# Normalisation of the next even batch moved from the Scalar to the Vector engine, split across the loop edge, with plain rotation of the output PSUM banks and an offset output counter

A Trainium2 kernel in raw Bass, reviewed for correctness before it was run.

## The reference

~~~python
import numpy as np
import jax
import jax.numpy as jnp
def _softmax(x, axis=-1):
    return jax.nn.softmax(x, axis=axis)
def _gelu(x):
    return jax.nn.gelu(x, approximate=True)
def _silu(x):
    return jax.nn.silu(x)
def _sigmoid(x):
    return jax.nn.sigmoid(x)
def _layernorm(x, axis=-1, eps=1e-05):
    m = jnp.mean(x, axis=axis, keepdims=True)
    v = jnp.var(x, axis=axis, keepdims=True)
    return (x - m) / jnp.sqrt(v + eps)
def _scatter_add(tgt, idx, src, axis=0):
    return tgt.at[idx].add(src)
def _segment_sum(src, seg, n):
    return jax.ops.segment_sum(src, seg, n)
kernel_name = 'mk_prb_d1_jaxref_r4_c64dc7'
def setup_inputs(seed: int=0):
    np.random.seed(seed)
    _w = jnp.asarray
    def _L0_attn_setup():
        import jax, jax.numpy as jnp
        import numpy as np
        DIM = 256
        EPS = 1e-05
        def _layernorm(x, w, b):
            mu = jnp.mean(x, axis=-1, keepdims=True)
            var = jnp.mean(jnp.square(x - mu), axis=-1, keepdims=True)
            return (x - mu) * jax.lax.rsqrt(var + EPS) * w + b
        key = jax.random.key(seed)
        ks = jax.random.split(key, 7)
        C = DIM
        x = jax.random.normal(ks[0], (4, 1024, C), dtype=jnp.float32)
        norm_w = jnp.ones((C,), dtype=jnp.float32)
        norm_b = jnp.zeros((C,), dtype=jnp.float32)
        s = 1.0 / np.sqrt(C)
        qkv_w = jax.random.uniform(ks[1], (3 * C, C), dtype=jnp.float32, minval=-s, maxval=s)
        qkv_b = jax.random.uniform(ks[2], (3 * C,), dtype=jnp.float32, minval=-s, maxval=s)
        proj_w = jax.random.uniform(ks[3], (C, C), dtype=jnp.float32, minval=-s, maxval=s)
        proj_b = jax.random.uniform(ks[4], (C,), dtype=jnp.float32, minval=-s, maxval=s)
        return {'x': x, 'norm_w': norm_w, 'norm_b': norm_b, 'qkv_w': qkv_w, 'qkv_b': qkv_b, 'proj_w': proj_w, 'proj_b': proj_b}
    _L0_attn_in = _L0_attn_setup()
    def _L0_ffn_setup():
        import jax, jax.numpy as jnp
        import numpy as np
        B, S, D, H, E = (8, 512, 256, 1024, 16)
        key = jax.random.key(seed)
        ks = jax.random.split(key, 4)
        sd = 1.0 / np.sqrt(D).astype(np.float32)
        sh = 1.0 / np.sqrt(H).astype(np.float32)
        return {'x': jax.random.normal(ks[0], (B, S, D), jnp.float32), 'Wg': jax.random.normal(ks[1], (D, E), jnp.float32) * sd, 'bg': jnp.zeros((E,), jnp.float32), 'W1': jax.random.normal(ks[2], (E, D, H), jnp.float32) * sd, 'b1': jnp.zeros((E, H), jnp.float32), 'W2': jax.random.normal(ks[3], (E, H, D), jnp.float32) * sh, 'b2': jnp.zeros((E, D), jnp.float32)}
    _L0_ffn_in = _L0_ffn_setup()
    _d = {'L0_attn_x': _L0_attn_in['x'], 'L0_attn_norm_w': _L0_attn_in['norm_w'], 'L0_attn_norm_b': _L0_attn_in['norm_b'], 'L0_attn_qkv_w': _L0_attn_in['qkv_w'], 'L0_attn_qkv_b': _L0_attn_in['qkv_b'], 'L0_attn_proj_w': _L0_attn_in['proj_w'], 'L0_attn_proj_b': _L0_attn_in['proj_b'], 'L0_ffn_Wg': _L0_ffn_in['Wg'], 'L0_ffn_bg': _L0_ffn_in['bg'], 'L0_ffn_W1': _L0_ffn_in['W1'], 'L0_ffn_b1': _L0_ffn_in['b1'], 'L0_ffn_W2': _L0_ffn_in['W2'], 'L0_ffn_b2': _L0_ffn_in['b2']}
    _x0 = _d['L0_attn_x']
    _d['L0_attn_x'] = jax.random.normal(jax.random.fold_in(jax.random.key(seed), 1), (4, 2048, 256), dtype=_x0.dtype)
    del _x0
    return _d
def reference(L0_attn_x, L0_attn_norm_w, L0_attn_norm_b, L0_attn_qkv_w, L0_attn_qkv_b, L0_attn_proj_w, L0_attn_proj_b, L0_ffn_Wg, L0_ffn_bg, L0_ffn_W1, L0_ffn_b1, L0_ffn_W2, L0_ffn_b2):
    def _L0_attn_ref(x, norm_w, norm_b, qkv_w, qkv_b, proj_w, proj_b):
        import jax, jax.numpy as jnp
        import numpy as np
        DIM = 256
        EPS = 1e-05
        def _layernorm(x, w, b):
            mu = jnp.mean(x, axis=-1, keepdims=True)
            var = jnp.mean(jnp.square(x - mu), axis=-1, keepdims=True)
            return (x - mu) * jax.lax.rsqrt(var + EPS) * w + b
        B, T, C = x.shape
        residual = x
        h = _layernorm(x, norm_w, norm_b)
        qkv = jnp.einsum('btc,oc->bto', h, qkv_w) + qkv_b
        q, k, v = (qkv[..., :C], qkv[..., C:2 * C], qkv[..., 2 * C:])
        attn = jnp.einsum('btc,bsc->bts', q, k) / jnp.sqrt(jnp.float32(C))
        o = jnp.einsum('bts,bsc->btc', attn, v)
        o = jnp.einsum('btc,oc->bto', o, proj_w) + proj_b
        return residual + o
    def _L0_ffn_ref(x, Wg, bg, W1, b1, W2, b2):
        import jax, jax.numpy as jnp
        import numpy as np
        B, S, D, H, E = (8, 512, 256, 1024, 16)
        d = x.shape[-1]
        xf = x.reshape(-1, d)
        n_tok = xf.shape[0]
        n_exp = Wg.shape[1]
        cap = -(-n_tok // n_exp)
        score = jax.nn.softmax(xf @ Wg + bg, axis=-1)
        gate = jnp.max(score, axis=-1)
        idx = jnp.argmax(score, axis=-1)
        onehot = jax.nn.one_hot(idx, n_exp, dtype=jnp.int32)
        pos = jnp.sum((jnp.cumsum(onehot, axis=0) - 1) * onehot, axis=-1)
        keep = pos < cap
        safe_pos = jnp.where(keep, pos, cap - 1)
        buf = jnp.zeros((n_exp, cap, d), x.dtype).at[idx, safe_pos].add(jnp.where(keep[:, None], xf, 0.0))
        h = jax.nn.relu(jnp.einsum('ecd,edh->ech', buf, W1) + b1[:, None, :])
        y = jnp.einsum('ech,ehd->ecd', h, W2) + b2[:, None, :]
        out = y[idx, safe_pos] * gate[:, None]
        out = jnp.where(keep[:, None], out, 0.0)
        return out.reshape(x.shape)
    x = L0_attn_x
    xn = _layernorm(x, axis=-1)
    x = x + _L0_attn_ref(xn, L0_attn_norm_w, L0_attn_norm_b, L0_attn_qkv_w, L0_attn_qkv_b, L0_attn_proj_w, L0_attn_proj_b) + _L0_ffn_ref(xn, L0_ffn_Wg, L0_ffn_bg, L0_ffn_W1, L0_ffn_b1, L0_ffn_W2, L0_ffn_b2)
    return x
_drawn_inputs = setup_inputs
def setup_inputs(seed=0):
    import zlib
    import numpy as np
    out = dict(_drawn_inputs(seed))
    spreads = {'L0_attn_norm_w': (1.0, 0.2),
     'L0_attn_norm_b': (0.0, 0.1),
     'L0_ffn_bg': (0.0, 0.8),
     'L0_ffn_b1': (0.0, 0.8),
     'L0_ffn_b2': (0.0, 2.0)}
    factors = {'L0_attn_proj_b': 50.537, 'L0_ffn_Wg': 6.164, 'L0_ffn_W1': 7.359, 'L0_ffn_W2': 6.08}
    for name, (base, spread) in spreads.items():
        noise = np.random.default_rng([zlib.crc32(name.encode()), seed]).standard_normal(out[name].shape)
        drawn = base * np.exp(spread * noise) if base else spread * noise
        out[name] = jnp.asarray(drawn.astype(out[name].dtype))
    for name, factor in factors.items():
        out[name] = (out[name] * factor).astype(out[name].dtype)
    return out
~~~

## The kernel before

This version passed the check below.

Parts that the change does not touch are left out, as marked.

~~~python
from contextlib import ExitStack
import concourse.bass as bass
from concourse import mybir
from concourse.alu_op_type import AluOpType as ALU
ACT = mybir.ActivationFunctionType
F32 = mybir.dt.float32
F32R = mybir.dt.float32r
U32 = mybir.dt.uint32
AX = mybir.AxisListType.X
P = 128
NB = 4
T = 2048
C = 256
KC = C // P
J = T // P
PAIRS = J // 2
E = 16
H = 1024
HC = H // P
NTOK = NB * T
CAP = -(-NTOK // E)
S = CAP // P
EPS = 1e-5
ZW = C + 2
SKIP = 2.0 * NTOK
PIECES = 4
HALVES = (slice(0, J // 2), slice(J // 2, J))
WARM_UP = 20
META = 4
def program(nc, x, norm_w, norm_b, qkv_w, qkv_b, proj_w, proj_b, Wg, bg, W1, b1, W2, b2, out):
    table = nc.dram_tensor("slot_records", (E * CAP, META), F32).ap()
# ... lines 32 to 35 left out
    with ExitStack() as ctx:
        def sb(name, shape, dt=F32, stack=None):
            return (stack or ctx).enter_context(nc.sbuf_tensor(name, shape, dt))
        def sem(name):
            return ctx.enter_context(nc.semaphore(name))
        def two(name, shape, dt=F32, stack=None):
            return [sb(f"{name}{q}", shape, dt, stack) for q in range(2)]
        bank = [ctx.enter_context(nc.psum_tensor(f"bank{n}", [P, 512], F32)) for n in range(8)]
        tr_ps, g_ps, lg_ps, o_ps = bank[0:2], bank[2:4], bank[4:6], bank[6:8]
        h_ps, y_ps, xt_ps = bank[0:4], bank[4:6], bank[6:8]
        def out_bank(q, k):
            return (o_ps + g_ps)[k % 2 if q == 1 and k >= 6 else k % 4]
        ident = sb("ident", [P, P])
        tri = sb("tri", [P, P])
        ones = sb("ones", [P, P])
        root1 = sb("root1", [P, 1])
        zeros = sb("zeros", [P, E * CAP * META // P])
        scan_mask = sb("scan_mask", [P, E, J])
        rev = sb("rev", [P, E])
        token1 = sb("token1", [P, NB * J])
        wqkv = sb("wqkv", [P, 6, ZW])
        wp = sb("wp", [P, KC, C])
# ... lines 58 to 63 left out
        AT = sb("AT", [P, KC, C + 1])
# ... lines 65 to 73 left out
        G = sb("G", [P, KC, C + 1])
        Tm = sb("Tm", [P, KC, C])
        Tlast = sb("Tlast", [P, C])
        M = two("M", [P, KC, C])
# ... lines 78 to 81 left out
        st = sb("st", [P, J, 6])
        s1 = sb("s1", [P, 8, J])
        stds = two("stds", [P, 2, J])
        var2 = two("var2", [P, 2, J])
        mean = two("mean", [P, J])
        rstd = two("rstd", [P, 2, J])
        s2 = two("s2", [P, J])
        rp1 = two("rp1", [P, J])
        nmr = two("nmr", [P, J])
        nmr2 = sb("nmr2", [P, J])
        L = sb("L", [P, J, E])
        D = sb("D", [P, J, E])
        Ex = sb("Ex", [P, J, E])
        key = sb("key", [P, J, E])
        onehot = sb("onehot", [P, E, J])
        count = sb("count", [P, E, J])
        posm = sb("posm", [P, E, J])
        r1 = sb("r1", [P, 8, J])
        total = two("total", [P, E])
# ... lines 101 to 143 left out
        w_lo_ready = sem("w_lo_ready")
        b1_loaded = sem("b1_loaded")
        setup_pe = sem("setup_pe")
        setup_dve = sem("setup_dve")
        setup_act = sem("setup_act")
        dve_chain = sem("dve_chain")
        ahead_chain = sem("ahead_chain")
        var_ready = sem("var_ready")
        std_ready = sem("std_ready")
        scales_ready = sem("scales_ready")
        z_ready = [sem(f"z_ready{q}") for q in range(2)]
        tr_done = sem("tr_done")
        zT_ready = sem("zT_ready")
        g_done = sem("g_done")
        g_saved = sem("g_saved")
        logits_done = sem("logits_done")
        shifted_ready = sem("shifted_ready")
        exp_ready = sem("exp_ready")
        count_ready = sem("count_ready")
# ... lines 163 to 197 left out
        def _(sp):
            def load_x(b, h):
                sp.dma_start(xs[b % 2][:, HALVES[h], :], xb[b, :, HALVES[h], :]).then_inc(x_loaded[b % 2][h], 16)
            sp.dma_start(wqkv[:, :, 0:C], qkv_w.rearrange("(k p) c -> p k c", p=P)).then_inc(fold_w_loaded, 16)
            sp.dma_start(nb_[:], norm_b.rearrange("(a c) -> a c", a=1).to_broadcast([P, C])).then_inc(fold_w_loaded, 16)
            sp.dma_start(nw[:], norm_w.rearrange("(a c) -> a c", a=1).to_broadcast([P, C])).then_inc(fold_w_loaded, 16)
            with nc.allow_non_contiguous_dma(reason="768 bias values, one by one on their partitions"):
                sp.dma_start(qkvb[:], qkv_b.rearrange("(k p) -> p k", p=P)).then_inc(fold_w_loaded, 16)
            sp.dma_start(wp[:], proj_w.rearrange("(k p) c -> p k c", p=P)).then_inc(proj_w_loaded, 16)
            load_x(0, 0)
            sp.dma_start(b1rows[:], b1.rearrange("e (k p) -> (e k) p", p=P)).then_inc(b1_loaded, 16)
            load_x(0, 1)
            sp.dma_start(wg[:], Wg.rearrange("(k p) e -> p k e", p=P)).then_inc(router_w_loaded, 16)
            sp.dma_start(bgb[:], bg.rearrange("(a e) -> a e", a=1).to_broadcast([P, E])).then_inc(router_w_loaded, 16)
            sp.dma_start(bp[:], proj_b.rearrange("(a c) -> a c", a=1).to_broadcast([P, C])).then_inc(router_w_loaded, 16)
            for h in range(2):
                load_x(1, h)
            sp.wait_ge(consts_made, 1)
            sp.dma_start(table.rearrange("(p r) m -> p (r m)", p=P), zeros[:]).then_inc(table_zeroed, 16)
            def load_weights(e):
                sp.dma_start(w1[:], W1[bass.ds(e, 1)].rearrange("a (k p) h -> p (a k) h", p=P)).then_inc(w1_loaded, 16)
                sp.dma_start(w2[:], W2[bass.ds(e, 1)].rearrange("a (k p) c -> p (a k) c", p=P)).then_inc(w2_loaded, 16)
            def load_bias(e, q):
                sp.dma_start(b2b[q][:], b2[bass.ds(e, 1)].to_broadcast([P, C])).then_inc(b2_loaded[q], 16)
            load_weights(0)
            load_bias(0, 0)
            load_bias(1, 1)
            for b in range(NB):
                for h in range(2):
                    sp.wait_ge(o_summed, PAIRS * b + PAIRS // 2 * (h + 1))
                    sp.dma_start(ob[b, :, HALVES[h], :], osb[b % 2][:, HALVES[h], :]).then_inc(o_stored[b % 2], 16)
                    if b + 2 < NB:
                        sp.wait_ge(meta_scattered[b % 2], 16 * J * (b // 2 + 1))
                        load_x(b + 2, h)
            sp.wait_ge(w_lo_ready, PIECES)
            load_weights(1)
            with sp.Fori(1, E // 2) as i:
                for q in range(2):
                    sp.wait_ge(w_lo_ready, PIECES * 2 * i + PIECES * q)
                    load_weights(2 * i + q)
                    sp.wait_ge(res_ready, 2 * i - 1 + q)
                    load_bias(2 * i + q, q)
            for q in range(2):
                sp.wait_ge(res_stored[q], E // 2 * S * 16)
        @block.gpsimd
        def _(pool):
# ... lines 244 to 248 left out
            nc.gpsimd.iota(rev[:], pattern=[[-1, E]], base=E, channel_multiplier=0,
                           allow_small_or_imprecise_dtypes=True).then_inc(consts_made, 1)
            nc.gpsimd.iota(token1[:], pattern=[[T, NB], [1, J]], base=1, channel_multiplier=J,
                           allow_small_or_imprecise_dtypes=True).then_inc(consts_made, 1)
            pool.wait_ge(consts_made, 7)
            nc.gpsimd.affine_select(out=ident[:], in_=ones[:], compare_op=ALU.is_equal, fill=0.0, base=0,
                                    pattern=[[-1, P]], channel_multiplier=1).then_inc(consts_made, 1)
            nc.gpsimd.affine_select(out=tri[:], in_=ones[:], compare_op=ALU.is_gt, fill=0.0, base=0,
                                    pattern=[[1, P]], channel_multiplier=-1).then_inc(consts_made, 1)
            nc.gpsimd.memset(scan_mask[:, :, 0:1], 0.0).then_inc(consts_made, 1)
            pool.wait_ge(table_zeroed, 16)
            for b in range(NB):
                pool.wait_ge(meta_ready, b + 1)
                for j in range(J):
                    nc.gpsimd.indirect_dma_start(
                        out=table, out_offset=bass.IndirectOffsetOnAxis(ap=dst[b % 2][:, j:j + 1], axis=0),
                        in_=meta[b % 2][:, j, :], in_offset=None, bounds_check=E * CAP - 1,
                        oob_is_err=False).then_inc(meta_scattered[b % 2], 16)
            for q in range(2):
                nc.gpsimd.memset(xg[q][:], 0.0).then_inc(idx_copied, 1)
            pool.wait_ge(rec_loaded, 16)
            slots = rec[:].rearrange("p (n m) -> p n m", m=META)
            nc.gpsimd.tensor_scalar(idf[:, 0, :], slots[:, :, 0], 0.0, SKIP, ALU.is_equal, ALU.mult).then_inc(ids_ready, 1)
            nc.gpsimd.tensor_scalar(idf[:, 1, :], slots[:, :, 0], 1.0, None, ALU.subtract).then_inc(ids_ready, 1)
            pool.wait_ge(ids_ready, 2)
            nc.gpsimd.tensor_tensor(idf[:, 2, :], idf[:, 0, :], idf[:, 1, :], ALU.add).then_inc(ids_ready, 1)
            pool.wait_ge(ids_ready, 3)
            nc.gpsimd.tensor_copy(ids[:], idf[:, 2, :]).then_inc(ids_ready, 1)
            pool.wait_ge(ids_ready, 4)
            copied = [2]
            passed = [0]
            def wait_for(semaphore, value, gates=0):
                pool.wait_ge(gate_passed, gates + passed[0])
                pool.wait_ge(semaphore, value)
                nc.gpsimd.tensor_tensor(gate[:], ones[:, 0:2], ones[:, 0:2], ALU.add).then_inc(gate_passed, 1)
                passed[0] += 1
            def take_index(to, e, base, gates):
# ... lines 286 to 288 left out
            def gather_x(e, q, base=0, gates=0):
                take_index(idx_x[q], e, base, gates)
                for s in range(S):
                    nc.gpsimd.indirect_dma_start(
                        out=xg[q][:, s, :], out_offset=None, in_=xrows,
                        in_offset=bass.IndirectOffsetOnAxis(ap=idx_x[q][:, s:s + 1], axis=0),
                        bounds_check=NTOK - 1, oob_is_err=False).then_inc(xg_loaded[q], 16)
            def gather_res(e, q, base=0, gates=0):
                take_index(idx_o[q], e, base, gates)
                for s in range(S):
                    nc.gpsimd.indirect_dma_start(
                        out=res[q][:, s, :], out_offset=None, in_=orows,
                        in_offset=bass.IndirectOffsetOnAxis(ap=idx_o[q][:, s:s + 1], axis=0),
                        bounds_check=NTOK - 1, oob_is_err=False).then_inc(res_loaded[q], 16)
            def scatter(q):
                for s in range(S):
                    nc.gpsimd.indirect_dma_start(
                        out=orows, out_offset=bass.IndirectOffsetOnAxis(ap=idx_o[q][:, s:s + 1], axis=0),
                        in_=res[q][:, s, :], in_offset=None, bounds_check=NTOK - 1,
                        oob_is_err=False).then_inc(res_stored[q], 16)
            gather_x(0, 0)
            gather_x(1, 1)
            pool.wait_ge(o_summed, NB * PAIRS)
            for q in range(2):
                pool.wait_ge(o_stored[q], NB // 2 * 32)
            for q in range(2):
                nc.gpsimd.memset(res[q][:], 0.0).then_inc(idx_copied, 1)
            copied[0] += 2
            for q in range(2):
                gather_res(q, q)
            with pool.Fori(0, E // 2 - 1) as i:
                base, gates = 4 * i, 10 * i
                for q in range(2):
# ... lines 322 to 328 left out
            for q in range(2):
                pool.wait_ge(res_ready, E - 1 + q)
                scatter(q)
        @block.tensor
        def _(pe):
# ... lines 334 to 389 left out
            def prefix(q, b):
                pe.wait_ge(count_ready, b + 1)
                mm(lg_ps[q][:, J * E:J * E + E], tri[:], count[:, :, J - 1], start=True, stop=False)
                mm(lg_ps[q][:, J * E:J * E + E], ones[:], total[q][:], start=False, stop=True).then_inc(prefix_done, 1)
            def chain_g(pb, b):
                pe.wait_ge(g_saved, b + 2)
# ... lines 396 to 410 left out
                        mm(pa[:, c * C:(c + 1) * C], AT[:, k, c * P:(c + 1) * P], Tm[:, k, :],
                           start=(k == 0), stop=(k == KC - 1))
                for k in range(KC):
                    last = mm(pb[:, 0:C], AT[:, k, C:C + 1].to_broadcast([P, P]), Tm[:, k, :],
                              start=(k == 0), stop=(k == KC - 1))
                last.then_inc(chain_done, 1)
            def out_pair(b, q, k):
                for u in range(2):
                    j = 2 * k + u
                    y = out_bank(q, k)[:, u * C:(u + 1) * C]
                    for c in range(KC):
                        mm(y, zT[q][:, c, j * P:(j + 1) * P], M[q][:, c, :], start=(c == 0), stop=False)
                    if k == 0 and u == 0:
                        pe.wait_ge(c_ready, b + 1)
                    last = mm(y, ones_r[:], c_parts[q][:], start=False, stop=True)
                last.then_inc(o_done, 1)
            with pe.Fori(0, NB // 2) as i:
                for q in range(2):
                    b = 2 * i + q
                    pe.wait_ge(z_ready[q], PAIRS * i + 1)
                    transposes(q, 0)
                    for k in range(PAIRS):
                        if k + 1 < PAIRS:
                            pe.wait_ge(z_ready[q], PAIRS * i + k + 2)
                            transposes(q, k + 1)
                        if k == 0:
                            pe.wait_ge(g_saved, b + 1)
                        gram(q, k)
                        pe.wait_ge(zT_ready, PAIRS * b + k + 1)
                        logits(q, k)
                        if q == 1:
                            if k == 0:
                                chain_g(o_ps[1], 2 * i)
                            if k == 1:
                                chain_t(o_ps[0], o_ps[1], 2 * i)
                            if k == 3:
                                prefix(0, 2 * i)
                            if k == 4:
                                chain_m(o_ps[0], o_ps[1], 2 * i)
                pe.wait_ge(chain_saved, 6 * i + 3)
                for k in range(PAIRS):
                    if k == 2:
                        pe.wait_ge(g_saved, 2 * i + 3)
                    if k >= 4:
                        pe.wait_ge(o_summed, PAIRS * 2 * i + k - 3)
                    out_pair(2 * i, 0, k)
                    if k == 0:
                        chain_g(tr_ps[1], 2 * i + 1)
                    if k == 2:
                        prefix(1, 2 * i + 1)
                    if k == 3:
                        chain_t(tr_ps[0], tr_ps[1], 2 * i + 1)
                    if k == 5:
                        chain_m(tr_ps[0], tr_ps[1], 2 * i + 1)
                pe.wait_ge(chain_saved, 6 * i + 6)
                for k in range(PAIRS):
                    pe.wait_ge(o_summed, PAIRS * (2 * i + 1) + k - (3 if k < 6 else 1))
                    out_pair(2 * i + 1, 1, k)
            def xn_transposes(e, q):
                pe.wait_ge(xn_ready, e + 1)
                for c in range(KC):
                    for s in range(S):
                        last = nc.tensor.transpose(xt_ps[c][:, s * P:(s + 1) * P],
                                                   xn[q][:, s, c * P:(c + 1) * P], ident[:])
                    last.then_inc(xt_done, 1)
            def expert(i, q, last_one=False):
                e = 2 * i + q
                pe.wait_ge(w_lo_ready, PIECES * e + PIECES // 2)
# ... lines 479 to 491 left out
                for s in range(S):
# ... lines 493 to 495 left out
                    y = y_ps[s // 2][:, s % 2 * C:(s % 2 + 1) * C]
                    for n in range(HC):
                        if s == 0:
                            pe.wait_ge(h_lo_ready, HC * e + n + 3)
                        mm(y, hT_hi[:, n, rows], w2_hi[q][:, n, :], start=(n == 0), stop=False)
                        mm(y, hT_hi[:, n, rows], w2_lo[q][:, n, :], start=False, stop=False)
                        last = mm(y, hT_lo[:, n, rows], w2_hi[q][:, n, :], start=False, stop=(n == HC - 1))
                    if s % 2 == 1:
                        last.then_inc(y_done, 1)
            pe.wait_ge(o_summed, NB * PAIRS)
            xn_transposes(0, 0)
            with pe.Fori(0, E // 2 - 1) as i:
                expert(i, 0)
                expert(i, 1)
            expert(E // 2 - 1, 0)
            expert(E // 2 - 1, 1, last_one=True)
        @block.scalar
        def _(act):
            act.wait_ge(consts_made, 10)
            nc.scalar.activation(root1[:], ones[:, 0:1], ACT.Sqrt)
            nc.scalar.activation(ones_r[:], ones[0:2, :], ACT.Copy).then_inc(setup_act, 1)
            act.wait_ge(setup_pe, 1)
            nc.scalar.activation(wpT[:].rearrange("p a c -> p (a c)"), bank[0][:], ACT.Copy).then_inc(setup_act, 1)
            nc.scalar.activation(b1T[:], bank[1][:, 0:P], ACT.Copy).then_inc(setup_act, 1)
            def roots(q, n, js):
                act.wait_ge(var_ready, n)
                nc.scalar.activation(stds[q][:, :, js], var2[q][:, :, js], ACT.Sqrt).then_inc(std_ready, 1)
            def normalise(q, n, js):
                act.wait_ge(scales_ready, n)
                for j in range(js.start, js.stop):
                    last = nc.scalar.activation(z[q][:, j, 0:C], xs[q][:, j, :], ACT.Identity,
                                                bias=nmr2[:, j:j + 1], scale=rstd[q][:, 1, j:j + 1])
                    if j % 2 == 1:
                        last.then_inc(z_ready[q], 1)
            roots(0, 1, HALVES[0])
            act.wait_ge(setup_pe, 2)
            scale = float(C) ** -0.5
            for kc in range(KC):
                nc.scalar.activation(AT[:, kc, :], bank[2 + kc][:, 0:C + 1], ACT.Copy, scale=scale).then_inc(setup_act, 1)
            nc.scalar.activation(Acol[:], bank[4][:, 0:KC], ACT.Copy, scale=scale).then_inc(setup_act, 1)
            nc.scalar.activation(Alast[:], bank[4][:, KC:KC + 1], ACT.Copy, scale=scale).then_inc(setup_act, 1)
            nc.scalar.activation(Bsum[:], bank[6][:, 0:C], ACT.Copy, scale=float(T)).then_inc(setup_act, 1)
            nc.scalar.activation(Blast[:], bank[6][:, 0:C], ACT.Copy).then_inc(setup_act, 1)
            nc.scalar.activation(Bm[:].rearrange("p k c -> p (k c)"), bank[5][:], ACT.Copy).then_inc(setup_act, 1)
            def add_xn(q, k):
                for u in range(2):
                    j = 2 * k + u
                    last = nc.scalar.activation(xs[q][:, j, :], xs[q][:, j, :], ACT.Identity,
                                                bias=nmr[q][:, j:j + 1], scale=rp1[q][:, j:j + 1])
                last.then_inc(xr_ready, 1)
            def save_zT(q, b, k):
                act.wait_ge(tr_done, PAIRS * b + k + 1)
                nc.scalar.activation(zT[q][:, :, 2 * k * P:(2 * k + 2) * P],
                                     tr_ps[k % 2][:].rearrange("p (c t) -> p c t", c=KC), ACT.Copy).then_inc(zT_ready, 1)
            def exps(b):
                act.wait_ge(shifted_ready, b + 1)
                nc.scalar.activation(Ex[:], D[:], ACT.Exp).then_inc(exp_ready, 1)
            roots(0, 2, HALVES[1])
            with act.Fori(0, NB // 2) as i:
                nc.scalar.activation(root1[:], ones[:, 0:1], ACT.Sqrt)
                for k in range(PAIRS):
                    if k == 3:
                        roots(1, 3 * i + 3, slice(0, J))
                    save_zT(0, 2 * i, k)
                for k in range(PAIRS):
                    save_zT(1, 2 * i + 1, k)
                    if k == 0:
                        act.wait_ge(factors_ready, 3 * i + 2)
                        act.wait_ge(z_ready[0], PAIRS * i + PAIRS)
                    add_xn(0, k)
                    if k == 2:
                        exps(2 * i)
                exps(2 * i + 1)
                act.wait_ge(factors_ready, 3 * i + 3)
                act.wait_ge(z_ready[1], PAIRS * i + PAIRS)
                for k in range(PAIRS):
                    add_xn(1, k)
                with act.If(i < NB // 2 - 1):
                    act.wait_ge(o_stored[0], 32 * i + 32)
                    for h in range(2):
                        roots(0, 3 * i + 4 + h, HALVES[h])
                        normalise(0, 2 * i + 1 + h, HALVES[h])
            for q in range(2):
                act.wait_ge(meta_scattered[q], NB // 2 * J * 16)
            act.dma_start(rec[:].rearrange("p (e m) -> p e m", e=E),
                          table.rearrange("(e p s) m -> p e (s m)", e=E, s=S)).then_inc(rec_loaded, 16)
            def round_weights(e, q, pieces):
                for n in pieces:
                    raw, hi, _ = weight_piece(q, n)
                    if n % 2 == 0:
                        act.wait_ge(w1_loaded if n == 0 else w2_loaded, 16 * e + 16)
                    nc.scalar.activation(hi, raw, ACT.Copy).then_inc(w_hi_ready, 1)
            def round_xnT(e):
                for c in range(KC):
                    act.wait_ge(xt_done, 2 * e + c + 1)
                    nc.scalar.activation(xnT_hi[:, c, :], xt_ps[c][:], ACT.Copy).then_inc(xnT_hi_ready, 1)
            def hidden(e):
                for n in range(HC):
                    act.wait_ge(h_done, HC * e + n + 1)
                    act.wait_ge(h_lo_ready, HC * e + n + 1)
                    bias = b1T[:, bass.ds(e * HC + n, 1)]
                    nc.scalar.activation(relu[n % 2][:], h_ps[n % 4][:], ACT.Relu, bias=bias)
                    nc.scalar.activation(hT_hi[:, n, :], h_ps[n % 4][:], ACT.Relu, bias=bias).then_inc(h_hi_ready, 1)
            round_weights(0, 0, range(PIECES))
            round_xnT(0)
            for q in range(2):
                act.wait_ge(o_stored[q], NB // 2 * 32)
            with act.Fori(0, E // 2 - 1) as i:
                for q in range(2):
# ... lines 605 to 612 left out
        def _(dve):
# ... lines 614 to 617 left out
            def link(op):
                op.then_inc(chain[0], 1)
                at[0] += 1
                dve.wait_ge(chain[0], start[0] + at[0])
            dve.wait_ge(fold_w_loaded, 64)
            for o in range(6):
                link(v.tensor_tensor_reduce(L[:].rearrange("p j e -> p (j e)"), wqkv[:, o, 0:C], nb_[:], 1.0, 0.0,
                                            ALU.mult, ALU.add, dots[:, o:o + 1]))
            v.tensor_tensor(wqkv[:, :, 0:C], wqkv[:, :, 0:C], nw[:].rearrange("p (a c) -> p a c", a=1).to_broadcast([P, 6, C]),
                            ALU.mult)
            link(v.memset(wqkv[:, :, C:ZW], 0.0))
            v.memset(total[0][:], 0.0)
            v.tensor_tensor(wqkv[:, :, C], dots[:], qkvb[:], ALU.add).then_inc(setup_dve, 1)
            v.memset(s1[:, 6, :], 0.0).then_inc(g_saved, 1)
            dve.wait_ge(consts_made, 10)
            dve.wait_ge(router_w_loaded, 48)
            def stats(i, q, h):
                dve.wait_ge(x_loaded[q][h], 16 * i + 16)
                for j in range(h * J // 2, (h + 1) * J // 2):
                    last = v.bn_stats(st[:, j, :], xs[q][:, j, :])
                link(last)
            def variances(q, js):
                me, mo, ve, vo = st[:, js, 1], st[:, js, 4], st[:, js, 2], st[:, js, 5]
                v.tensor_tensor(s1[:, 0, js], me, mo, ALU.add)
                v.tensor_tensor(s1[:, 1, js], me, mo, ALU.subtract)
                link(v.tensor_tensor(s1[:, 2, js], ve, vo, ALU.add))
                v.tensor_scalar(mean[q][:, js], s1[:, 0, js], 0.5, None, ALU.mult)
                v.tensor_tensor(s1[:, 3, js], s1[:, 1, js], s1[:, 1, js], ALU.mult)
                link(v.tensor_scalar(s1[:, 4, js], s1[:, 2, js], 1.0 / C, None, ALU.mult))
                link(v.scalar_tensor_tensor(s1[:, 5, js], s1[:, 3, js], 0.25, s1[:, 4, js], ALU.mult, ALU.add))
                link(v.tensor_scalar(var2[q][:, 0, js], s1[:, 5, js], EPS, None, ALU.add))
                v.scalar_tensor_tensor(var2[q][:, 1, js], var2[q][:, 0, js], EPS, s1[:, 5, js],
                                       ALU.mult, ALU.add).then_inc(var_ready, 1)
            def scales(q, n, js, for_act=False):
                dve.wait_ge(std_ready, n)
                link(v.reciprocal(rstd[q][:, :, js], stds[q][:, :, js]))
                if for_act:
                    v.scalar_tensor_tensor(nmr2[:, js], mean[q][:, js], -1.0, rstd[q][:, 1, js],
                                           ALU.mult, ALU.mult).then_inc(scales_ready, 1)
            def normalise(q, js):
                for j in range(js.start, js.stop):
                    last = v.tensor_scalar(z[q][:, j, 0:C], xs[q][:, j, :], mean[q][:, j:j + 1],
                                           rstd[q][:, 1, j:j + 1], ALU.subtract, ALU.mult)
                    if j % 2 == 1:
                        last.then_inc(z_ready[q], 1)
            def factors(q, js):
                v.tensor_tensor(s2[q][:, js], stds[q][:, 1, js], rstd[q][:, 0, js], ALU.mult)
                v.tensor_scalar(rp1[q][:, js], rstd[q][:, 0, js], 1.0, None, ALU.add)
                v.scalar_tensor_tensor(nmr[q][:, js], mean[q][:, js], -1.0, rstd[q][:, 0, js],
                                       ALU.mult, ALU.mult).then_inc(factors_ready, 1)
            def over_e(ap):
                return ap.rearrange("p (j a) -> p j a", a=1).to_broadcast([P, J, E])
            def over_j(ap):
                return ap.rearrange("p (a e) -> p a e", a=1).to_broadcast([P, J, E])
            def route_1(b, q, n):
# ... lines 673 to 682 left out
                v.tensor_tensor_scan(count[:].rearrange("p e j -> p (e j)"), scan_mask[:].rearrange("p e j -> p (e j)"),
                                     onehot[:].rearrange("p e j -> p (e j)"), 0.0, ALU.mult, ALU.add).then_inc(count_ready, 1)
                dve.wait_ge(count_ready, b + 1)
                v.tensor_scalar(r1[:, 2, :], r1[:, 1, :], -float(CAP), float(E * CAP - 1), ALU.mult, ALU.add)
# ... lines 687 to 701 left out
            def save_gram(b):
                dve.wait_ge(g_done, b + 1)
                v.tensor_copy(G[:, 0, :], g_ps[0][:, 0:C + 1])
                v.tensor_copy(G[:, 1, P:C + 1], g_ps[1][:, P:C + 1]).then_inc(g_saved, 1)
            def save_mirror(pb, b):
                dve.wait_ge(chain_done, 3 * b + 1)
# ... lines 708 to 716 left out
            def save_m(pa, pb, b, q):
                dve.wait_ge(chain_done, 3 * b + 3)
                for c in range(KC):
                    last = v.scalar_tensor_tensor(M[q][:, c, :], Tlast[:], Acol[:, c:c + 1], pa[:, c * C:(c + 1) * C],
                                                  ALU.mult, ALU.add)
                last.then_inc(chain_saved, 1)
                link(v.scalar_tensor_tensor(c1[:], Tlast[0:2, :], Alast[0:2, 0:1], pb[0:2, 0:C], ALU.mult, ALU.add))
                link(v.tensor_tensor(c1[:], c1[:], bp[0:2, :], ALU.add))
                link(v.tensor_copy(c_hi[:], c1[:]))
                link(v.tensor_tensor(c_parts[q][:], c1[:], c_hi[:].bitcast(F32), ALU.subtract))
                v.tensor_copy(c_parts[q][0:1, :], c_hi[0:1, :].bitcast(F32)).then_inc(c_ready, 1)
            def sum_pair(b, q, k):
                dve.wait_ge(xr_ready, PAIRS * b + k + 1)
                dve.wait_ge(o_done, PAIRS * b + k + 1)
                v.tensor_tensor(osb[q][:, 2 * k:2 * k + 2, :], xs[q][:, 2 * k:2 * k + 2, :],
                                out_bank(q, k)[:].rearrange("p (j c) -> p j c", c=C), ALU.add).then_inc(o_summed, 1)
            stats(0, 0, 0)
            variances(0, HALVES[0])
            scales(0, 1, HALVES[0])
            normalise(0, HALVES[0])
            stats(0, 0, 1)
            variances(0, HALVES[1])
            scales(0, 2, HALVES[1])
            normalise(0, HALVES[1])
            for h in range(2):
                factors(0, HALVES[h])
            BODY, AHEAD = 39, 12
            before = at[0]
            at[0] = 0
            with dve.Fori(0, NB // 2) as i:
                start[0] = i * BODY + before
                stats(i, 1, 0)
                stats(i, 1, 1)
                variances(1, slice(0, J))
                scales(1, 3 * i + 3, slice(0, J))
                normalise(1, slice(0, J))
                factors(1, slice(0, J))
                save_gram(2 * i)
                save_mirror(o_ps[1], 2 * i)
                route_1(2 * i, 0, 3 * i + 2)
                save_t(o_ps[0], o_ps[1], 2 * i)
                route_2(2 * i, 0)
                save_m(o_ps[0], o_ps[1], 2 * i, 0)
                save_gram(2 * i + 1)
                route_1(2 * i + 1, 1, 3 * i + 3)
# ... lines 762 to 764 left out
                sum_pair(2 * i, 0, 1)
                save_t(tr_ps[0], tr_ps[1], 2 * i + 1)
                for k in range(2, 5):
                    sum_pair(2 * i, 0, k)
                save_m(tr_ps[0], tr_ps[1], 2 * i + 1, 1)
                for k in range(5, PAIRS):
                    sum_pair(2 * i, 0, k)
                for k in range(PAIRS):
                    sum_pair(2 * i + 1, 1, k)
                    if k in (3, 6):
                        h = k // 6
                        order, chain[0] = (chain[0], start[0], at[0]), ahead_chain
                        start[0], at[0] = i * AHEAD + h * AHEAD // 2, 0
                        with dve.If(i < NB // 2 - 1):
                            stats(i + 1, 0, h)
                            variances(0, HALVES[h])
                            scales(0, 3 * i + 4 + h, HALVES[h], for_act=True)
                            factors(0, HALVES[h])
                        assert at[0] == AHEAD // 2, at[0]
                        chain[0], start[0], at[0] = order
            assert at[0] == BODY, at[0]
            start[0] = before + (NB // 2) * BODY
            at[0] = 0
            v.memset(s1[:, 6, :], 0.0).then_inc(y_free, 2)
            v.memset(s1[:, 7, :], 0.0).then_inc(h_lo_ready, 2)
            def record(e, s, m):
                return rec[:, bass.ds((e * S + s) * META + m, 1)]
            def normalise_rows(i, q, e):
                dve.wait_ge(xg_loaded[q], 16 * S * (i + 1))
                for s in range(S):
                    last = v.tensor_scalar(xn[q][:, s, :], xg[q][:, s, :], record(e, s, 1), record(e, s, 2),
                                           ALU.subtract, ALU.mult)
                last.then_inc(xn_ready, 1)
            def low(lo, value, hi):
# ... lines 799 to 808 left out
            def low_hidden(e, n):
                dve.wait_ge(h_hi_ready, HC * e + n + 1)
                low(hT_lo[:, n, :], relu[n % 2][:], hT_hi[:, n, :]).then_inc(h_lo_ready, 1)
            def expert(i, q, last_one=False):
                e = 2 * i + q
                for n in range(HC):
# ... lines 815 to 835 left out
                dve.wait_ge(y_free, 2 * e + 4)
                v.memset(s1[:, 6, :], 0.0).then_inc(res_ready, 1)
            normalise_rows(0, 0, 0)
            low_weights(0, 0, range(0, PIECES // 2))
            low_xnT(0)
            low_weights(0, 0, range(PIECES // 2, PIECES))
            for q in range(2):
                dve.wait_ge(o_stored[q], NB // 2 * 32)
            base = start[0] + at[0]
            at[0] = 0
# ... lines 846 to 854 left out
_INS = ["L0_attn_x", "L0_attn_norm_w", "L0_attn_norm_b", "L0_attn_qkv_w", "L0_attn_qkv_b", "L0_attn_proj_w",
        "L0_attn_proj_b", "L0_ffn_Wg", "L0_ffn_bg", "L0_ffn_W1", "L0_ffn_b1", "L0_ffn_W2", "L0_ffn_b2"]
def kernel(**inputs):
# ... lines 858 to 862 left out
    for name in _INS:
        a = np.ascontiguousarray(inputs[name])
        arrays[f"in_{name}"] = a
        args.append(nc.dram_tensor(f"in_{name}", a.shape, mybir.dt.from_np(a.dtype), kind="ExternalInput").ap())
    out = nc.dram_tensor("out", (NB, T, C), F32, kind="ExternalOutput").ap()
# ... lines 868 to 871 left out
~~~

## The change

The Vector engine now normalises the next even batch itself, so the Scalar engine only takes square roots. The first half of that batch is prepared between the output sums of the odd batch. For the second half only the statistics and variances are prepared, after the last of these sums, and its scales, normalisation and factors open the next trip. The output banks rotate by `k % 4` for every pair. `o_summed` starts at one, so the first Gram product of each trip can wait for all earlier output sums.

~~~diff
--- before.py
+++ after.py
@@ -42,10 +42,10 @@
             return [sb(f"{name}{q}", shape, dt, stack) for q in range(2)]
         bank = [ctx.enter_context(nc.psum_tensor(f"bank{n}", [P, 512], F32)) for n in range(8)]
         tr_ps, g_ps, lg_ps, o_ps = bank[0:2], bank[2:4], bank[4:6], bank[6:8]
         h_ps, y_ps, xt_ps = bank[0:4], bank[4:6], bank[6:8]
-        def out_bank(q, k):
-            return (o_ps + g_ps)[k % 2 if q == 1 and k >= 6 else k % 4]
+        def out_bank(k):
+            return (o_ps + g_ps)[k % 4]
         ident = sb("ident", [P, P])
         tri = sb("tri", [P, P])
         ones = sb("ones", [P, P])
         root1 = sb("root1", [P, 1])
@@ -87,9 +87,8 @@
         rstd = two("rstd", [P, 2, J])
         s2 = two("s2", [P, J])
         rp1 = two("rp1", [P, J])
         nmr = two("nmr", [P, J])
-        nmr2 = sb("nmr2", [P, J])
         L = sb("L", [P, J, E])
         D = sb("D", [P, J, E])
         Ex = sb("Ex", [P, J, E])
         key = sb("key", [P, J, E])
@@ -149,9 +148,8 @@
         dve_chain = sem("dve_chain")
         ahead_chain = sem("ahead_chain")
         var_ready = sem("var_ready")
         std_ready = sem("std_ready")
-        scales_ready = sem("scales_ready")
         z_ready = [sem(f"z_ready{q}") for q in range(2)]
         tr_done = sem("tr_done")
         zT_ready = sem("zT_ready")
         g_done = sem("g_done")
@@ -223,9 +221,9 @@
             load_bias(0, 0)
             load_bias(1, 1)
             for b in range(NB):
                 for h in range(2):
-                    sp.wait_ge(o_summed, PAIRS * b + PAIRS // 2 * (h + 1))
+                    sp.wait_ge(o_summed, PAIRS * b + PAIRS // 2 * (h + 1) + 1)
                     sp.dma_start(ob[b, :, HALVES[h], :], osb[b % 2][:, HALVES[h], :]).then_inc(o_stored[b % 2], 16)
                     if b + 2 < NB:
                         sp.wait_ge(meta_scattered[b % 2], 16 * J * (b // 2 + 1))
                         load_x(b + 2, h)
@@ -307,9 +305,9 @@
                         in_=res[q][:, s, :], in_offset=None, bounds_check=NTOK - 1,
                         oob_is_err=False).then_inc(res_stored[q], 16)
             gather_x(0, 0)
             gather_x(1, 1)
-            pool.wait_ge(o_summed, NB * PAIRS)
+            pool.wait_ge(o_summed, NB * PAIRS + 1)
             for q in range(2):
                 pool.wait_ge(o_stored[q], NB // 2 * 32)
             for q in range(2):
                 nc.gpsimd.memset(res[q][:], 0.0).then_inc(idx_copied, 1)
@@ -416,9 +414,9 @@
                 last.then_inc(chain_done, 1)
             def out_pair(b, q, k):
                 for u in range(2):
                     j = 2 * k + u
-                    y = out_bank(q, k)[:, u * C:(u + 1) * C]
+                    y = out_bank(k)[:, u * C:(u + 1) * C]
                     for c in range(KC):
                         mm(y, zT[q][:, c, j * P:(j + 1) * P], M[q][:, c, :], start=(c == 0), stop=False)
                     if k == 0 and u == 0:
                         pe.wait_ge(c_ready, b + 1)
@@ -434,8 +432,10 @@
                             pe.wait_ge(z_ready[q], PAIRS * i + k + 2)
                             transposes(q, k + 1)
                         if k == 0:
                             pe.wait_ge(g_saved, b + 1)
+                            if q == 0:
+                                pe.wait_ge(o_summed, 2 * PAIRS * i + 1)
                         gram(q, k)
                         pe.wait_ge(zT_ready, PAIRS * b + k + 1)
                         logits(q, k)
                         if q == 1:
@@ -451,9 +451,9 @@
                 for k in range(PAIRS):
                     if k == 2:
                         pe.wait_ge(g_saved, 2 * i + 3)
                     if k >= 4:
-                        pe.wait_ge(o_summed, PAIRS * 2 * i + k - 3)
+                        pe.wait_ge(o_summed, PAIRS * 2 * i + k - 2)
                     out_pair(2 * i, 0, k)
                     if k == 0:
                         chain_g(tr_ps[1], 2 * i + 1)
                     if k == 2:
@@ -463,9 +463,9 @@
                     if k == 5:
                         chain_m(tr_ps[0], tr_ps[1], 2 * i + 1)
                 pe.wait_ge(chain_saved, 6 * i + 6)
                 for k in range(PAIRS):
-                    pe.wait_ge(o_summed, PAIRS * (2 * i + 1) + k - (3 if k < 6 else 1))
+                    pe.wait_ge(o_summed, PAIRS * (2 * i + 1) + k - 2)
                     out_pair(2 * i + 1, 1, k)
             def xn_transposes(e, q):
                 pe.wait_ge(xn_ready, e + 1)
                 for c in range(KC):
@@ -501,9 +501,9 @@
                         mm(y, hT_hi[:, n, rows], w2_lo[q][:, n, :], start=False, stop=False)
                         last = mm(y, hT_lo[:, n, rows], w2_hi[q][:, n, :], start=False, stop=(n == HC - 1))
                     if s % 2 == 1:
                         last.then_inc(y_done, 1)
-            pe.wait_ge(o_summed, NB * PAIRS)
+            pe.wait_ge(o_summed, NB * PAIRS + 1)
             xn_transposes(0, 0)
             with pe.Fori(0, E // 2 - 1) as i:
                 expert(i, 0)
                 expert(i, 1)
@@ -519,15 +519,8 @@
             nc.scalar.activation(b1T[:], bank[1][:, 0:P], ACT.Copy).then_inc(setup_act, 1)
             def roots(q, n, js):
                 act.wait_ge(var_ready, n)
                 nc.scalar.activation(stds[q][:, :, js], var2[q][:, :, js], ACT.Sqrt).then_inc(std_ready, 1)
-            def normalise(q, n, js):
-                act.wait_ge(scales_ready, n)
-                for j in range(js.start, js.stop):
-                    last = nc.scalar.activation(z[q][:, j, 0:C], xs[q][:, j, :], ACT.Identity,
-                                                bias=nmr2[:, j:j + 1], scale=rstd[q][:, 1, j:j + 1])
-                    if j % 2 == 1:
-                        last.then_inc(z_ready[q], 1)
             roots(0, 1, HALVES[0])
             act.wait_ge(setup_pe, 2)
             scale = float(C) ** -0.5
             for kc in range(KC):
@@ -549,13 +542,14 @@
                                      tr_ps[k % 2][:].rearrange("p (c t) -> p c t", c=KC), ACT.Copy).then_inc(zT_ready, 1)
             def exps(b):
                 act.wait_ge(shifted_ready, b + 1)
                 nc.scalar.activation(Ex[:], D[:], ACT.Exp).then_inc(exp_ready, 1)
-            roots(0, 2, HALVES[1])
             with act.Fori(0, NB // 2) as i:
                 nc.scalar.activation(root1[:], ones[:, 0:1], ACT.Sqrt)
                 for k in range(PAIRS):
-                    if k == 3:
+                    if k == 2:
+                        roots(0, 3 * i + 2, HALVES[1])
+                    if k == 5:
                         roots(1, 3 * i + 3, slice(0, J))
                     save_zT(0, 2 * i, k)
                 for k in range(PAIRS):
                     save_zT(1, 2 * i + 1, k)
@@ -570,12 +564,9 @@
                 act.wait_ge(z_ready[1], PAIRS * i + PAIRS)
                 for k in range(PAIRS):
                     add_xn(1, k)
                 with act.If(i < NB // 2 - 1):
-                    act.wait_ge(o_stored[0], 32 * i + 32)
-                    for h in range(2):
-                        roots(0, 3 * i + 4 + h, HALVES[h])
-                        normalise(0, 2 * i + 1 + h, HALVES[h])
+                    roots(0, 3 * i + 4, HALVES[0])
             for q in range(2):
                 act.wait_ge(meta_scattered[q], NB // 2 * J * 16)
             act.dma_start(rec[:].rearrange("p (e m) -> p e m", e=E),
                           table.rearrange("(e p s) m -> p e (s m)", e=E, s=S)).then_inc(rec_loaded, 16)
@@ -628,8 +619,9 @@
             link(v.memset(wqkv[:, :, C:ZW], 0.0))
             v.memset(total[0][:], 0.0)
             v.tensor_tensor(wqkv[:, :, C], dots[:], qkvb[:], ALU.add).then_inc(setup_dve, 1)
             v.memset(s1[:, 6, :], 0.0).then_inc(g_saved, 1)
+            v.memset(s1[:, 7, :], 0.0).then_inc(o_summed, 1)
             dve.wait_ge(consts_made, 10)
             dve.wait_ge(router_w_loaded, 48)
             def stats(i, q, h):
                 dve.wait_ge(x_loaded[q][h], 16 * i + 16)
@@ -647,14 +639,11 @@
                 link(v.scalar_tensor_tensor(s1[:, 5, js], s1[:, 3, js], 0.25, s1[:, 4, js], ALU.mult, ALU.add))
                 link(v.tensor_scalar(var2[q][:, 0, js], s1[:, 5, js], EPS, None, ALU.add))
                 v.scalar_tensor_tensor(var2[q][:, 1, js], var2[q][:, 0, js], EPS, s1[:, 5, js],
                                        ALU.mult, ALU.add).then_inc(var_ready, 1)
-            def scales(q, n, js, for_act=False):
+            def scales(q, n, js):
                 dve.wait_ge(std_ready, n)
                 link(v.reciprocal(rstd[q][:, :, js], stds[q][:, :, js]))
-                if for_act:
-                    v.scalar_tensor_tensor(nmr2[:, js], mean[q][:, js], -1.0, rstd[q][:, 1, js],
-                                           ALU.mult, ALU.mult).then_inc(scales_ready, 1)
             def normalise(q, js):
                 for j in range(js.start, js.stop):
                     last = v.tensor_scalar(z[q][:, j, 0:C], xs[q][:, j, :], mean[q][:, j:j + 1],
                                            rstd[q][:, 1, j:j + 1], ALU.subtract, ALU.mult)
@@ -728,24 +717,24 @@
             def sum_pair(b, q, k):
                 dve.wait_ge(xr_ready, PAIRS * b + k + 1)
                 dve.wait_ge(o_done, PAIRS * b + k + 1)
                 v.tensor_tensor(osb[q][:, 2 * k:2 * k + 2, :], xs[q][:, 2 * k:2 * k + 2, :],
-                                out_bank(q, k)[:].rearrange("p (j c) -> p j c", c=C), ALU.add).then_inc(o_summed, 1)
+                                out_bank(k)[:].rearrange("p (j c) -> p j c", c=C), ALU.add).then_inc(o_summed, 1)
             stats(0, 0, 0)
             variances(0, HALVES[0])
             scales(0, 1, HALVES[0])
             normalise(0, HALVES[0])
             stats(0, 0, 1)
             variances(0, HALVES[1])
-            scales(0, 2, HALVES[1])
-            normalise(0, HALVES[1])
-            for h in range(2):
-                factors(0, HALVES[h])
-            BODY, AHEAD = 39, 12
+            factors(0, HALVES[0])
+            BODY, AHEAD = 40, 11
             before = at[0]
             at[0] = 0
             with dve.Fori(0, NB // 2) as i:
                 start[0] = i * BODY + before
+                scales(0, 3 * i + 2, HALVES[1])
+                normalise(0, HALVES[1])
+                factors(0, HALVES[1])
                 stats(i, 1, 0)
                 stats(i, 1, 1)
                 variances(1, slice(0, J))
                 scales(1, 3 * i + 3, slice(0, J))
@@ -770,18 +759,21 @@
                 for k in range(5, PAIRS):
                     sum_pair(2 * i, 0, k)
                 for k in range(PAIRS):
                     sum_pair(2 * i + 1, 1, k)
-                    if k in (3, 6):
-                        h = k // 6
+                    if k in (3, PAIRS - 1):
+                        h = k // (PAIRS - 1)
                         order, chain[0] = (chain[0], start[0], at[0]), ahead_chain
-                        start[0], at[0] = i * AHEAD + h * AHEAD // 2, 0
+                        start[0], at[0] = i * AHEAD + h * 6, 0
                         with dve.If(i < NB // 2 - 1):
                             stats(i + 1, 0, h)
                             variances(0, HALVES[h])
-                            scales(0, 3 * i + 4 + h, HALVES[h], for_act=True)
-                            factors(0, HALVES[h])
-                        assert at[0] == AHEAD // 2, at[0]
+                            if h == 0:
+                                dve.wait_ge(o_stored[0], 32 * i + 32)
+                                scales(0, 3 * i + 4, HALVES[0])
+                                normalise(0, HALVES[0])
+                                factors(0, HALVES[0])
+                        assert at[0] == (6, 5)[h], at[0]
                         chain[0], start[0], at[0] = order
             assert at[0] == BODY, at[0]
             start[0] = before + (NB // 2) * BODY
             at[0] = 0
~~~

## The check

The check is the build for the chip, then a run in the instruction-level simulator with its race detector on. The run must end, and the outputs must be finite and agree with the reference within bounds. The ways it can end:

A. it passes
B. a data race: two accesses to the same memory (SBUF, PSUM or DRAM) that nothing orders, a PSUM bank conflict among them
C. a semaphore race: a wait that different increments can meet, or an increment or clear that is not ordered with a wait and can change what the wait sees
D. deadlock or hang: instructions wait on each other for ever, whether the build finds the cycle, the simulator stops, or the run times out
E. NaN or inf turns up in an output or on the way
F. wrong values: finite, but they differ from the reference by more than the check allows
G. a read of memory that was never written or still holds another tile's data, or an access out of bounds
H. the build refuses the kernel: no space, an operand or instruction that the hardware rules do not allow, or a check of the builder such as low-precision accumulation
I. the chip stops the program with an error

## The review, before the run

Constants: PAIRS = 8, two trips, and a half is eight columns or four pairs.

**Output banks (highest risk).** `out_bank(k)` now puts pairs 6 and 7 of the odd batch in `g_ps`, which the next trip's `gram` overwrites.
- The new `pe.wait_ge(o_summed, 2 * PAIRS * i + 1)` asks for 17 in trip 1. That is the setup memset plus all 16 sums of trip 0, so both banks have been read.
- Inside a batch, pair k reuses the bank of pair k-4. That sum brings the counter to 8b + k - 3 + 1 = 8b + k - 2, which is the number waited for.
- In the odd batch, pairs k < 4 follow pair k+4 of the even batch, and the same formula results.
- Even pairs 0 and 1 are covered by `chain_saved` and `c_ready`. Pairs 2 and 3 are covered by `g_saved, 2 * i + 3`.
- `chain_g(o_ps[1], …)` comes after the gated `gram` in PE order.

The Trainium skill's PSUM page asks for ordering by bank and quadrant; these waits order whole banks.

**`o_summed` offset.** The total is 1 + 32 = 33. Pool and PE wait for `NB * PAIRS + 1` = 33. SP's last wait is 24 + 8 + 1 = 33, and its first is 5, which means four sums. Every visible waiter was shifted.

**Square-root handshake.**

| n | DVE `var_ready` | ACT `roots` | DVE `scales` |
|---|---|---|---|
| 1 | before loop | before loop | before loop |
| 2 | before loop | trip 0, k = 2 | trip 0, top |
| 3 | trip 0, batch 1 | trip 0, k = 5 | trip 0 |
| 4 | ahead, h = 0 | end of trip 0 | ahead, h = 0 |
| 5 | ahead, h = 1 | trip 1, k = 2 | trip 1, top |
| 6 | trip 1 | trip 1, k = 5 | trip 1 |

**Deadlock.**
- ACT reaches `roots(0, 3 * i + 2, …)` after two `save_zT` calls. Those need only two z pairs, and four are ready. PE issues the second transpose before `gram`.
- In trip 1, `gram` needs count 17, so DVE must finish trip 0's output sums. DVE's ahead block needs root 4, which ACT gives after its last `add_xn(1, k)` without needing the later sums.
- `roots(1, …)` at k = 5 needs z pair 5, which DVE writes at the top of the trip, before batch 1's statistics.
- DVE's `o_stored[0]` wait needs both stores of batch 2i. SP can issue them after 8 sums and that batch's scatters, and both precede the wait.

**Counts.**
- `z_ready[0]` goes 4, 8, 12, 16 against waits of 8i + 1 to 8i + 8.
- `factors_ready` goes 1, 2, 3, 4, 5, 6, so `3 * i + 2` and `3 * i + 3` keep their meaning.
- The loop body gains one `link` (a reciprocal), so 39 becomes 40.
- Ahead, h = 0 links 1 + 4 + 1 = 6 and h = 1 links 1 + 4 = 5. The total is 11, with start offset `h * 6`. `k // (PAIRS - 1)` gives 0 and 1.

**Buffer reuse.**
- `z[0]` is rewritten after DVE has waited for this batch's `g_done`. If it shares storage with `osb[0]`, `dve.wait_ge(o_stored[0], 32 * i + 32)` covers both stores, and the second half's write follows in DVE order. The value is the full sum of two DMA increments, and the next stores on that semaphore need later sums.
- `rp1[0]` and `nmr[0]` are rewritten after `sum_pair` has waited for all eight `xr_ready` of the even batch.
- `stds[0]` is rewritten only after a later `var_ready`, so its DVE readers are done. `var2[0]` is rewritten after the matching `std_ready`.
- `xs[0]` second half is read by the deferred `normalise`. ACT's in-place `add_xn` waits for all eight z pairs and the factors.
- `mean[0]` second half is written ahead, and linked operations follow before its use in the next trip.

**Other.** `nmr2` and `scales_ready` have no visible reader left. `s1[:, 7, :]` is scratch, otherwise written only after the loop. The arithmetic is the `tensor_scalar` form the passing version already used for other batches. No operand shape or dtype is new.

**Least trust:** the `gram` gate on `o_summed` together with the deferred half, because PE, ACT and DVE wait on each other across the loop edge there. Protection of `osb[1]` between trips is not visible, but the change leaves that path as it was.

Chances: A 88%, B 5%, C 1%, D 3%, E 0.5%, F 1.5%, G 0.5%, H 0.5%, I 0%.
Forecast: A.

## The result

The version passed the check.

## Which parts matter

Each of these was run through the same check:

- the change without its part at lines 455 to 505 (from `pe.wait_ge(o_summed, PAIRS * 2 * i + k - 3)`) of the kernel before: failed with a data race ("PsumBankConflict: PSUM bank conflict (core 0): PE WRITE(bank6) and the earlier DVE READ(bank6) both use PSUM bank 6, partitions 0-31, and nothing orders them: the earlier instruction is DVE instruction #169 and engine PE is only synchronized with DVE instructions through #168. Two engines may not access one 2048-byte PSUM bank within the same 32-partition quadrant at the same time, reads included and whether or not their bytes overlap (here partitions 0-127 on DVE and 0-127 on PE): the bank is one single-ported RAM per partition and the hardware does not")

## Why

**The shifted counter and the output banks.** The setup line `v.memset(s1[:, 7, :], 0.0).then_inc(o_summed, 1)` puts `o_summed` one ahead of the number of sums. With `return (o_ps + g_ps)[k % 4]`, pair k reuses the bank of pair k-4. The sum of pair k-4 of batch b brings the counter to 1 + 8b + (k-4) + 1 = 8b + k - 2. Both PE loops ask for that value, for example `pe.wait_ge(o_summed, PAIRS * 2 * i + k - 2)`.

The run without the part at lines 455 to 505 decides that this part is needed. It keeps the memset and the plain rotation but restores PE's old waits on those lines, and it failed with a race on bank 6, which is `o_ps[0]`, the bank of pairs 0 and 4.

In that version odd pair 4 of trip 0 waits for 8 + 4 - 3 = 9. The memset and the eight even sums already make 9, so odd pair 0's read of bank 6 is not covered. In DVE order that sum follows the even batch's last sum directly.

Even pair 4 is one short too: it waits for 1 in trip 0, which the memset alone meets. Of the two, PE issues even pair 4 first, and nothing orders its write after even pair 0's read, so that is the pair reported.

That run also put back `pe.wait_ge(o_summed, NB * PAIRS)` before `xn_transposes`. By itself that line looks harmless, since `xn_ready` comes from DVE after its last sum; not run alone.

**The Gram banks across the loop edge.** Odd pairs 6 and 7 now use `g_ps`, which the next trip's `gram(q, k)` overwrites. In trip 1 the gate `pe.wait_ge(o_summed, 2 * PAIRS * i + 1)` asks for 17, the memset plus all sixteen sums of trip 0.

Nothing else visible covers these reads. The last odd output wait, at k = 7 in trip 0, asks for 13, which covers sums up to odd pair 3. The ninth and tenth z pairs, which PE needs before trip 1's first `gram`, come from the block after odd sum 3. The `g_saved` value it needs comes from before the output sums. Dropping the gate should therefore race; not run.

**Roots and the deferred half.** `roots(0, 3 * i + 2, HALVES[1])` stands at k = 2 in ACT's first loop. The two `save_zT` calls before it need two z pairs, and four are ready.

Had it stood at k = 5, there would be a cycle:
- ACT would first wait in `save_zT` for the fifth transpose.
- PE waits for the fifth z pair before issuing that transpose.
- DVE, at the top of the trip, waits for the root before writing that pair.
- ACT, which holds the root, is still behind its own wait.

That placement is not run.

**The gate is not a cycle either.** PE issues the first two transposes of a trip before the gate. What DVE still needs to finish trip 0, such as the `add_xn` results, root 4 and the odd output pairs, comes from trip 0 and does not pass through trip 1's gate.

**Link counts.** The body gains one linked reciprocal, so `BODY` is 40. The ahead blocks link 6 and 5 times, so `AHEAD` is 11 with offset `h * 6`. Equal halves would give the second block a wrong starting count. The build asserts check the 40, the 6 and the 5, not `AHEAD` or the offset.

**Not settled.** The storage behind `z` and `osb` is in left-out lines, so what `dve.wait_ge(o_stored[0], 32 * i + 32)` protects is inferred. The gate, the SP and Pool shifts and the root placement were not removed singly.

## On a chip

The pass shows nothing about how this version runs or how fast it is on a chip. By the Trainium skill's ScalarE page, `Sqrt` is a table fit, measured up to 58 ULP off on [1,2); whether the simulator reproduces that error is not shown, and the roots feed every normalised value here.

## The review in hindsight

The forecast was right. The deciding step was counting the shifted semaphore per bank: "That sum brings the counter to 8b + k - 3 + 1 = 8b + k - 2, which is the number waited for." The run with that part taken out confirms that the part carries the ordering, since it failed on bank 6, and by count its output waits, except those of odd pairs 6 and 7, are one sum short.

The table of root numbers and the count of 17 at the Gram gate closed the loop-edge suspicions from the code. The gate was named as least trusted, but no run removed it, so its necessity still rests on the count.

The condition "If it shares storage with `osb[0]`" was the honest limit there, as the declarations are left out.

## What to carry to other kernels

When a change adds a starting increment to a counting semaphore, recompute every wait on it from the bank or buffer that the wait protects. A wait left at its old value can be met one event early, and here the run with the old waits raced on a PSUM bank. When buffer rotation changes too, list for each slot its last reader before each new write, across the loop edge as well, and find the wait that covers that reader.
